# A change to a kernel

A Trainium2 kernel in raw Bass. Each change is traced through the code before it is run; then its result is given, and at the end why.

## The inputs

The reference program's inputs, by name, type and shape:

~~~text
x: float32 [3125, 256]
src: int32 [50000]
dst: int32 [50000]
L0_gnn_W_in: float32 [256, 256]
L0_gnn_b_in: float32 [256]
L0_gnn_W_out: float32 [256, 256]
L0_gnn_b_out: float32 [256]
L1_gnn_W0: float32 [256, 256]
L1_gnn_att_src0: float32 [1, 8, 32]
L1_gnn_att_dst0: float32 [1, 8, 32]
L1_gnn_b0: float32 [256]
L1_gnn_W1: float32 [64, 256]
L1_gnn_att_src1: float32 [1, 1, 64]
L1_gnn_att_dst1: float32 [1, 1, 64]
L1_gnn_b1: float32 [64]
L2_gnn_W: float32 [256, 256]
L2_gnn_att_src: float32 [4, 64]
L2_gnn_att_dst: float32 [4, 64]
L2_gnn_bias: float32 [256]
L3_gnn_weight: float32 [256, 256]
L3_gnn_attn_l: float32 [4, 64]
L3_gnn_attn_r: float32 [4, 64]
~~~

## The kernel

This version passes the check below. Parts that the changes do not touch are left out, as marked.

~~~python
import concourse.bass as bass
from concourse import mybir
from contextlib import ExitStack
F32 = mybir.dt.float32
I32 = mybir.dt.int32
BF16 = mybir.dt.bfloat16
ALU = mybir.AluOpType
ACT = mybir.ActivationFunctionType
AX = mybir.AxisListType
DVE_ENGINE = mybir.EngineType.DVE
PE_ENGINE = mybir.EngineType.PE
N, D, E = 3125, 256, 50000
P = 128
NT = -(-N // P)
NPAD = NT * P
NLAST = N - (NT - 1) * P
ET = -(-E // P)
STEPS = ET + NT - 1
HALF = 4
RING = 8
OHR = 4
# ... lines 22 to 25 left out
TG = -(-ET // P)
PADF = 4096.0
# ... lines 28 to 34 stand in the diff
KSTEPS = 6
BIG = 3.0e38
EPS_LN = 1e-5
CH = 5
def gnn_kernel(nc, x_in, src_in, dst_in, win, b_in, wout, b_out, w0, as0, ad0, b0,
               w2, as2, ad2, b2, w3, al3, ar3, out):
    ctx = ExitStack()
    with ctx:
        def sb(name, shape, dt=F32):
            return ctx.enter_context(nc.sbuf_tensor(name, shape, dt))
# ... lines 45 to 47 left out
        def sem(name):
            s = nc.alloc_semaphore(name=name)
            phase_sems.append(s)
            return s
        def end_phase():
            nc.clear_and_free_semaphores(phase_sems)
            nc.all_engine_barrier()
            phase_sems.clear()
        def dram(name, shape, dt=F32):
            return nc.dram_tensor(name, shape, dt, kind="Internal").ap()
        t_term = dram("t_term", (NPAD, D))
        t_h1 = dram("t_h1", (NPAD, D + 8))
        t_h2 = dram("t_h2", (NPAD, D + 4))
        t_h3 = dram("t_h3", (NPAD, D + 4))
        t_as1 = dram("t_as1", (NPAD, 8))
        t_as2 = dram("t_as2", (NPAD, 4))
        t_al3 = dram("t_al3", (NPAD, 4))
        t_mx1 = dram("t_mx1", (P * RUN, 8))
        t_mx2 = dram("t_mx2", (P * RUN, 4))
        def rows(t):
            return t.rearrange("(b p) d -> p b d", p=P)
        x = sb("x", [P, NT, D])
        feat = sb("feat", [P, NT * SW])
        acc = sb("acc", [P, NT * SW])
# ... lines 72 to 78 stand in the diff
        msg_flat = sb("msg_flat", [P, RING * HALF * SW])
# ... lines 80 to 92 stand in the diff
        score_tab = sb("score_tab", [P, NT * MAXH])
        run_place = sb("run_place", [P, RUNPAD])
        run_tile = sb("run_tile", [P, RUNPAD])
        small_ring = sb("small_ring", [P, MAXPC * MAXH])
# ... lines 97 to 101 left out
        head_src = sb("head_src", [P, NT], I32)
        head_dst = sb("head_dst", [P, NT], I32)
# ... lines 104 to 107 left out
        stat = sb("stat", [P, 4, NT])
        kinv = sb("kinv", [P, KSTEPS])
        ident = sb("ident", [P, P])
# ... lines 111 to 115 left out
        psum_a = pb("psum_a", [P, 4, 512])
        psum_t = pb("psum_t", [P, 2, 512])
        psum_tb = psum_t[:, :, :].bitcast(BF16)
        psum_e = pb("psum_e", [P, 2, 512])
# ... lines 120 to 143 left out
        v_loaded = sem("v_loaded")
# ... lines 145 to 153 left out
        w_copied = sem("w_copied")
        tables_ready = sem("tables_ready")
        with nc.Block() as block:
            @block.sync
            def _(sp):
                sp.wait_ge(pads_set, 5)
                for k, a in enumerate((src_in, dst_in)):
                    full = (TG - 1) * P
# ... lines 162 to 174 left out
                sp.dma_start(prev_i[0:1, 1:RUN], dst_in[0:RUN - 1].rearrange("(p e) -> p e", p=1)).then_inc(runs_loaded, 16)
                sp.dma_start(prev_i[1:P - 1, :], dst_in[RUN - 1:whole - 1].rearrange("(p e) -> p e", e=RUN)).then_inc(runs_loaded, 16)
                sp.dma_start(prev_i[P - 1:P, 0:RLAST], dst_in[whole - 1:E - 1].rearrange("(p e) -> p e", p=1)).then_inc(runs_loaded, 16)
            @block.scalar
            def _(act):
                act.dma_start(wraw[:, 0, :, :], win.rearrange("(k p) n -> p k n", p=P)).then_inc(w_loaded, 16)
                act.dma_start(wraw[:, 1, :, :], wout.rearrange("(k p) n -> p k n", p=P)).then_inc(w_loaded, 16)
                act.dma_start(wraw[:, 2, :, :], w0.rearrange("(k p) n -> p k n", p=P)).then_inc(w_loaded, 16)
# ... lines 183 to 190 stand in the diff
                    act.dma_start(att[:, k, :], a.rearrange("(a n) -> a n", a=1).to_broadcast([P, D])).then_inc(v_loaded, 16)
                act.wait_ge(x_loaded, 32)
# ... lines 193 to 199 stand in the diff
                nc.gpsimd.memset(raw_i[:, 1, :, :], int(PADF)).then_inc(pads_set, 1)
# ... lines 201 to 203 left out
                nc.gpsimd.memset(ident[:, :], 0.0).then_inc(pool_step, 1)
                nc.gpsimd.memset(lower[:, :], 1.0).then_inc(pool_step, 1)
                nc.gpsimd.memset(ones[:, :], 1.0).then_inc(pool_step, 1)
                nc.gpsimd.memset(acc[:, 2048:2048 + 2 * SPAD], 0.0).then_inc(pool_step, 1)
# ... lines 208 to 214 left out
            def _(pe):
                pe.wait_ge(consts_set, 2)
                pe.wait_ge(w_loaded, 48)
                for w in range(3):
                    for k in range(2):
                        for j in range(2):
                            last = nc.tensor.transpose(psum_a[:, w, k * D + j * P:k * D + (j + 1) * P],
# ... lines 222 to 231 left out
            def _(dve):
                done = [0]
                def link(ins):
                    done[0] += 1
                    ins.then_inc(setup_chain, 1)
                    dve.wait_ge(setup_chain, done[0])
# ... lines 238 to 278 left out
                link(V.tensor_scalar(run_cut[:, :], run_cut[:, :], -BIG, None, ALU.mult))
                link(V.tensor_scalar(part_i, run_src[:, :], P - 1, None, ALU.bitwise_and))
                link(V.tensor_copy(run_place[:, :], part_i))
# ... lines 282 to 288 stand in the diff
        def split_thirds(link, V, value, parts):
            for i in range(3):
# ... lines 291 to 339 stand in the diff
            fetched = [sem(f"{name}_fetched{a}") for a in range(RING)]
            idx_copied = sem(name + "_e_idx_copied")
            gate = sem(name + "_e_gate")
# ... lines 343 to 351 left out
            chain = sem(name + "_e_chain")
# ... lines 353 to 378 left out
            with nc.Block() as block:
                if not heads:
                    @block.sync
                    def _(sp):
                        def one(r):
                            for c in range(EC):
                                sp.wait_ge(term_ready, r * EC + c + 1)
                                sp.dma_start(rows(table)[:, c * CH:(c + 1) * CH, :],
                                             feat3[:, c * CH:(c + 1) * CH, 0:D]).then_inc(table_ready, 16)
                        loop_passes(sp, one)
                        sp.wait_ge(table_ready, 16 * EC * passes)
# ... lines 390 to 417 left out
                    def turn(g, a):
                        pe.wait_ge(oh_ready, g + 1)
                        for k in range(HALF):
                            last = nc.tensor.transpose(psum_tb[:, a % 2, k * P:(k + 1) * P], onehot_b(a % OHR, k), ident_b[:, :])
                        last.then_inc(t_done, 1)
# ... lines 423 to 475 left out
                    def copy_turned(g, a):
                        act.wait_ge(t_done, g + 1)
                        nc.scalar.copy(onehot_t[:, a % 2, :, :].rearrange("p k e -> p (k e)"),
                                       psum_tb[:, a % 2, 0:HALF * P]).then_inc(oht_ready, 1)
                    def exp(g, a):
                        act.wait_ge(z_ready, g + 1)
                        nc.scalar.activation(msg[:, a * HALF:(a + 1) * HALF, D:D + heads], z[:, a % 2, :, 0:heads],
                                             ACT.Exp).then_inc(w_ready, 1)
# ... lines 484 to 505 left out
                def _(dve):
# ... lines 507 to 536 left out
                    def one(r):
# ... lines 538 to 579 left out
                        V.tensor_scalar(invdeg[:, :], invdeg[:, :], kinv[:, bass.ds(r, 1)], None, ALU.mult).then_inc(chain, 1)
                        dve.wait_ge(chain, r * ECH + 4)
                        for c in range(EC):
                            b = slice(c * CH, (c + 1) * CH)
                            V.tensor_tensor(feat3[:, b, 0:D], acc3[:, b, 0:D],
                                            invdeg[:, b].unsqueeze(2).to_broadcast([P, CH, D]), ALU.mult).then_inc(term_ready, 1)
                        dve.wait_ge(term_ready, r * EC + EC)
                        V.tensor_tensor(total[:, :, :], total[:, :, :], feat3[:, :, 0:D], ALU.add).then_inc(total_added, 1)
                        dve.wait_ge(table_ready, (r * EC + EC) * 16)
# ... lines 589 to 741 stand in the diff
            pool_from = groups * HALF
            fetched = [sem(f"{name}_mf{a}") for a in range(2)]
            idx_copied = sem(name + "_m_idx")
            gate = sem(name + "_m_gate")
            gate_dve = sem(name + "_m_gate_dve")
# ... lines 747 to 756 left out
            chain = sem(name + "_m_chain")
            scanned = sem(name + "_m_scanned")
            turned = sem(name + "_m_turned")
# ... lines 760 to 772 left out
            QN = NT * nh
# ... lines 774 to 783 left out
            with nc.Block() as block:
# ... lines 785 to 808 left out
                def _(sp):
                    sp.wait_ge(scores_ready, 1)
                    sp.dma_start(t_mx.rearrange("(p j) h -> p (j h)", p=P), scan_s).then_inc(stored, 16)
                    sp.wait_ge(stored, 16)
                @block.tensor
                def _(pe):
                    def turn(g, a):
                        pe.wait_ge(oh_ready, g + 1)
                        for k in range(HALF):
                            last = nc.tensor.transpose(psum_tb[:, a % 2, k * P:(k + 1) * P], onehot_b(a, k), ident_b[:, :])
                        last.then_inc(t_done, 1)
# ... lines 820 to 845 left out
                def _(act):
                    def copy_turned(g, a):
                        act.wait_ge(t_done, g + 1)
                        nc.scalar.copy(onehot_tb[:, a % 2, 0:HALF * P],
                                       psum_tb[:, a % 2, 0:HALF * P]).then_inc(oht_ready, 1)
                    def group(g, a, first):
                        act.wait_ge(spread, g + 2)
                        copy_turned(g + AHEAD, (a + AHEAD) % OHR)
                    copy_turned(0, 0)
                    copy_turned(1, 1)
                    act.wait_ge(spread, 1)
                    copy_turned(2, 2)
                    loop_groups(act, group)
                    act.wait_ge(asked, 1)
                    nc.scalar.activation(wself[:, :, 0:nh], wself[:, :, 0:nh], ACT.Exp).then_inc(answered, 1)
                @block.vector
                def _(dve):
                    V = nc.vector
                    n = [0]
                    def link(ins):
                        n[0] += 1
                        ins.then_inc(chain, 1)
                        dve.wait_ge(chain, n[0])
# ... lines 869 to 872 left out
                    def group(g, a, first):
# ... lines 874 to 884 left out
                        for j in range(2):
                            q3 = ohq[:, b, 2 * j:2 * j + 2, :].unsqueeze(3).to_broadcast([P, 2, NT, nh])
                            V.tensor_tensor(sel[:, b, 2 * j:2 * j + 2, :].rearrange("p k (q h) -> p k q h", h=nh),
                                            psum_a[:, 2 * b + j, 0:2 * QN].rearrange("p (k q h) -> p k q h", k=2, h=nh),
                                            q3, ALU.mult).then_inc(picked if j else picked_half, 1)
                        dve.wait_ge(picked_half, g + 1)
# ... lines 891 to 896 stand in the diff
                    make_onehot(0, 0)
# ... lines 898 to 902 left out
                    for h in range(nh):
                        V.tensor_tensor_scan(scan3[:, :, h], run_cut[:, :], edge3[:, 0:RUN, h], -BIG,
                                             ALU.add, ALU.max).then_inc(chain, 1)
# ... lines 906 to 940 left out
        def last_edges():
            chain = sem("le_chain")
            summed = sem("le_summed")
            with nc.Block() as block:
                @block.tensor
                def _(pe):
                    nc.tensor.matmul(psum_a[:, 0, 0:NT], lower[:, :], deg[:, :], start=True, stop=True).then_inc(summed, 1)
                    nc.tensor.matmul(psum_a[:, 1, 0:NT], ones[:, :], deg[:, :], start=True, stop=True).then_inc(summed, 1)
                @block.vector
                def _(dve):
                    V = nc.vector
                    n = [0]
                    def link(ins):
                        n[0] += 1
                        ins.then_inc(chain, 1)
                        dve.wait_ge(chain, n[0])
# ... lines 957 to 959 left out
                    link(V.tensor_tensor_scan(stat[:, 0, :], stat[:, 3, :], stat[:, 1, :], 0.0, ALU.add, ALU.add))
                    link(V.tensor_tensor(stat[:, 0, :], stat[:, 0, :], stat[:, 3, :], ALU.subtract))
                    link(V.tensor_tensor(stat[:, 0, :], stat[:, 0, :], psum_a[:, 0, 0:NT], ALU.add))
                    link(V.tensor_scalar(stat[:, 0, :], stat[:, 0, :], -1.0, 0.0, ALU.add, ALU.max))
                    link(V.tensor_copy(last_edge[:, :], stat[:, 0, :]))
# ... lines 965 to 1012 stand in the diff
        'L2_gnn_bias', 'L3_gnn_weight', 'L3_gnn_attn_l', 'L3_gnn_attn_r']
# ... lines 1014 to 1030 left out
~~~

## The check

Each version is built for the chip and then run in the instruction-level simulator with its race detector on. The run must end, and the outputs must be finite and agree with the reference within bounds. A version can fail by a data race, a semaphore race, a deadlock, NaN or inf, wrong values, a read of memory that it has not written, or a refusal by the build. The simulator fills memory that was never written with NaN and refuses most reads of bytes that still belong to an earlier tile.

## Change 1, to the kernel above

~~~diff
--- before.py
+++ after.py
@@ -28,7 +28,7 @@
 RUN = -(-E // P)
 RUNPAD = -(-RUN // 8) * 8
 PTURNS = 4
-MAXPC = 34
+MAXPC = 38
 RLAST = E - (P - 1) * RUN
 MAXH = 8
 SW = D + 2 * MAXH
@@ -72,7 +72,7 @@
         total = sb("total", [P, NT, D])
         feat3 = feat[:, :].rearrange("p (b w) -> p b w", w=SW)
         acc3 = acc[:, :].rearrange("p (b w) -> p b w", w=SW)
-        weights = sb("weights", [P, 5, 2, D])
+        weights = sb("weights", [P, 5, 2, SW])
         wraw = sb("wraw", [P, 3, 2, D])
         bias = sb("bias", [P, 4, D])
         att = sb("att", [P, 6, D])
@@ -80,13 +80,21 @@
         msg = msg_flat[:, :].rearrange("p (s w) -> p s w", w=SW)
         tmp = msg_flat[:, 0:NT * D]
         tmp3 = tmp.rearrange("p (b d) -> p b d", d=D)
+        xs = msg_flat[:, NT * D:(NT + CH) * D].rearrange("p (t d) -> p t d", d=D)
         onehot = sb("onehot", [P, OHR, HALF, P])
+        xt = onehot[:, :, :, :].rearrange("p s k e -> p (s k e)")[:, 0:CH * D].rearrange(
+            "p (t d) -> p t d", d=D)
         onehot_t = sb("onehot_t", [P, 2, HALF, P])
         onehot_tb = onehot_t[:, :, :, :].rearrange("p s k e -> p s (k e)").bitcast(BF16)
         z = sb("z", [P, 2, HALF, MAXH])
         node_ad = sb("node_ad", [P, NT * 2 * MAXH])
         node_ad3 = node_ad[:, :].rearrange("p (b w) -> p b w", w=2 * MAXH)
         score_tab_b = sb("score_tab_b", [P, 3, NT * MAXH], BF16)
+        norm_part = sb("norm_part", [P, CH, 6])
+        mean_var = sb("mean_var", [P, CH, 2])
+        rstd = sb("rstd", [P, CH])
+        shift = sb("shift", [P, CH])
+        rden = sb("rden", [P, CH, MAXH])
         wself = sb("wself", [P, NT, MAXH])
         mx = sb("mx", [P, NT, MAXH])
         idx_ring = sb("idx_ring", [P, max(RING * HALF, MAXPC)], I32)
@@ -183,8 +191,8 @@
                 act.wait_ge(pads_set, 5)
                 act.dma_start(x[:, 0:NT - 1, :], x_in[0:(NT - 1) * P, :].rearrange("(b p) d -> p b d", p=P)).then_inc(x_loaded, 16)
                 act.dma_start(x[0:NLAST, NT - 1, :], x_in[(NT - 1) * P:N, :]).then_inc(x_loaded, 16)
-                act.dma_start(weights[:, 3, :, :], w2.rearrange("(k p) n -> p k n", p=P)).then_inc(v_loaded, 16)
-                act.dma_start(weights[:, 4, :, :], w3.rearrange("(k p) n -> p k n", p=P)).then_inc(v_loaded, 16)
+                act.dma_start(weights[:, 3, :, 0:D], w2.rearrange("(k p) n -> p k n", p=P)).then_inc(v_loaded, 16)
+                act.dma_start(weights[:, 4, :, 0:D], w3.rearrange("(k p) n -> p k n", p=P)).then_inc(v_loaded, 16)
                 for k, a in enumerate((b_in, b_out, b0, b2)):
                     act.dma_start(bias[:, k, :], a.rearrange("(a n) -> a n", a=1).to_broadcast([P, D])).then_inc(v_loaded, 16)
                 for k, a in enumerate((as0, ad0, as2, ad2, al3, ar3)):
@@ -193,7 +201,7 @@
                 act.wait_ge(v_loaded, 192)
                 for w in range(3):
                     act.wait_ge(w_turned, w + 1)
-                    nc.scalar.copy(weights[:, w, :, :], psum_a[:, w, :].rearrange("p (k n) -> p k n", k=2)).then_inc(w_copied, 1)
+                    nc.scalar.copy(weights[:, w, :, 0:D], psum_a[:, w, :].rearrange("p (k n) -> p k n", k=2)).then_inc(w_copied, 1)
             @block.gpsimd
             def _(pool):
                 nc.gpsimd.memset(raw_i[:, 0, :, :], 0).then_inc(pads_set, 1)
@@ -282,7 +290,7 @@
                 link(V.tensor_copy(run_tile[:, :], run_src[:, :]))
                 link(V.tensor_tensor(run_tile[:, :], run_tile[:, :], run_place[:, :], ALU.subtract))
                 link(V.tensor_scalar(run_tile[:, :], run_tile[:, :], 1.0 / P, None, ALU.mult))
-                V.memset(acc[:, 0:16], 0.0).then_inc(tables_ready, 1)
+                V.memset(weights[:, :, :, D:SW], 0.0).then_inc(tables_ready, 1)
                 dve.wait_ge(tables_ready, 1)
         def onehot_b(slot, k):
             return onehot[:, slot, k, :].bitcast(BF16)[:, 1:2 * P:2]
@@ -291,49 +299,244 @@
                 link(V.tensor_copy(parts[i], value))
                 if i < 2:
                     link(V.tensor_tensor(value, value, parts[i], ALU.subtract))
-        def project(name, source, w):
-            staged = sem(name + "_staged")
+        def transposed_at(t):
+            return (psum_t if t % 4 < 2 else psum_e)[:, t % 2, 0:D]
+        def product_at(t, width):
+            return psum_a[:, t % 4, 0:width]
+        def linker(eng, chain, c, per_chunk):
+            n = [0]
+            def link(ins):
+                n[0] += 1
+                assert n[0] <= per_chunk
+                ins.then_inc(chain, 1)
+                eng.wait_ge(chain, c * per_chunk + n[0])
+            return link
+        def norm_sums(dve, link, gate, y_tile):
+            V = nc.vector
+            dve.sem_inc(gate, 1)
+            for t in range(CH - 1):
+                V.bn_stats(norm_part[:, t, :], y_tile(t))
+            link(V.bn_stats(norm_part[:, CH - 1, :], y_tile(CH - 1)))
+            dve.sem_inc(gate, 1)
+            for t in range(CH - 1):
+                V.bn_aggr(mean_var[:, t, :], norm_part[:, t, :])
+            link(V.bn_aggr(mean_var[:, CH - 1, :], norm_part[:, CH - 1, :]))
+        def advance(name, kind, w, heads_in=0, heads_out=0, bias_row=0, t_feat=None, t_score=None, score_at=D):
+            norm = kind in ("plain", "elu", "relu")
+            sums = kind in ("elu", "relu")
+            width = SW if norm else D
+            NC = NT // CH
+            xs_ready = sem(name + "_xs_ready")
             turned = sem(name + "_turned")
-            copied = sem(name + "_copied")
+            xt_ready = sem(name + "_xt_ready")
             product = sem(name + "_product")
+            drained = sem(name + "_drained")
+            kept = sem(name + "_kept")
+            stats_ready = sem(name + "_stats_ready")
+            var_ready = sem(name + "_var_ready")
+            root_done = sem(name + "_root_done")
+            branch_ready = sem(name + "_branch_ready")
+            biased = sem(name + "_biased")
+            exp_done = sem(name + "_exp_done")
+            silu_done = sem(name + "_silu_done")
+            chain = sem(name + "_chain")
+            chain_sum = sem(name + "_chain_sum")
             stored = sem(name + "_stored")
-            gate = sem(name + "_gate")
-            stage = acc[:, 0:CH * D]
-            xt = acc[:, CH * D:2 * CH * D]
-            turn = psum_t[:, :, :].rearrange("p a b -> p (a b)")
-            prod = psum_a[:, :, :].rearrange("p a b -> p (a b)")[:, 0:CH * D]
-            src_flat = source[:, :, :].rearrange("p b d -> p (b d)")
-            turn_e = psum_e[:, 0, 0:D]
+            gate_act = sem(name + "_gate_act")
+            gate_dve = sem(name + "_gate_dve")
+            gate_pool = sem(name + "_gate_pool")
+            def chunk(t3, c):
+                return t3[:, bass.ds(c * CH, CH), 0:D]
+            def tile(t3, c, t, n=D):
+                return t3[:, bass.ds(c * CH + t, 1), 0:n].rearrange("p b d -> p (b d)")
             with nc.Block() as block:
+                @block.tensor
+                def _(pe):
+                    with pe.Fori(0, NC) as c:
+                        def turn(t):
+                            pe.wait_ge(xs_ready, c * CH + t + 1)
+                            for k in range(2):
+                                last = nc.tensor.transpose(transposed_at(t)[:, k * P:(k + 1) * P],
+                                                           xs[:, t, k * P:(k + 1) * P], ident[:, :])
+                            last.then_inc(turned, 1)
+                        def multiply(t):
+                            pe.wait_ge(xt_ready, c * CH + t + 1)
+                            if t == 0:
+                                pe.wait_ge(drained, c * CH + CH)
+                            elif t == 4:
+                                pe.wait_ge(drained, c * CH + CH + 1)
+                            for k in range(2):
+                                last = nc.tensor.matmul(product_at(t, width), xt[:, t, k * P:(k + 1) * P],
+                                                        weights[:, w, k, 0:width], start=(k == 0), stop=(k == 1))
+                            last.then_inc(product, 1)
+                        turn(0)
+                        for t in range(1, CH):
+                            turn(t)
+                            multiply(t - 1)
+                        multiply(CH - 1)
                 @block.scalar
                 def _(act):
-                    with act.Fori(0, NT // CH) as c:
-                        nc.scalar.copy(stage, src_flat[:, bass.ds(c * (CH * D), CH * D)]).then_inc(staged, 1)
-                        act.wait_ge(turned, c + 1)
-                        nc.scalar.copy(xt[:, 0:4 * D], turn).then_inc(copied, 1)
-                        nc.scalar.copy(xt[:, 4 * D:5 * D], turn_e).then_inc(copied, 1)
-                        act.wait_ge(product, c + 1)
-                        act.sem_inc(gate, 1)
+                    def fill(c, t):
+                        if norm:
+                            if t == 0:
+                                act.wait_ge(var_ready, c + 1)
+                                nc.scalar.activation(rstd[:, :], rstd[:, :], ACT.Sqrt).then_inc(root_done, 1)
+                                act.wait_ge(stats_ready, c + 1)
+                                act.wait_ge(kept, c + 1)
+                                act.sem_inc(gate_act, 1)
+                            nc.scalar.activation(xs[:, t, :], tile(total, c, t), ACT.Identity,
+                                                 bias=shift[:, t:t + 1], scale=rstd[:, t:t + 1]).then_inc(xs_ready, 1)
+                        else:
+                            nc.scalar.copy(xs[:, t, :], tile(x if kind == "in" else total, c, t)).then_inc(xs_ready, 1)
+                    def copy_turned(c, t):
+                        act.wait_ge(turned, c * CH + t + 1)
+                        if not norm:
+                            act.wait_ge(drained, c * CH + t + 1)
+                        act.sem_inc(gate_act, 1)
+                        nc.scalar.copy(xt[:, t, :], transposed_at(t)).then_inc(xt_ready, 1)
+                    def drain(c, t):
+                        act.wait_ge(product, c * CH + t + 1)
+                        act.sem_inc(gate_act, 1)
+                        nc.scalar.copy(tile(feat3, c, t, SW), product_at(t, SW)).then_inc(drained, 1)
+                    def exp(c):
+                        if norm:
+                            act.wait_ge(biased, c + 1)
+                        else:
+                            act.wait_ge(drained, (c + 1) * CH + CH)
+                        act.sem_inc(gate_act, 1)
+                        nc.scalar.activation(chunk(tmp3, c), chunk(total, c), ACT.Exp,
+                                             scale=1.0 if norm else -1.0).then_inc(exp_done, 1)
+                    def one(c, exp_between=False):
+                        for t in range(CH + 2):
+                            if t < CH:
+                                fill(c, t)
+                            if 1 <= t <= CH:
+                                copy_turned(c, t - 1)
+                            if norm and t >= 2:
+                                drain(c, t - 2)
+                            if exp_between and t == 2:
+                                exp(c - 1)
+                    if norm:
+                        act.sem_inc(drained, CH)
+                    if kind == "elu":
+                        exp(0)
+                        with act.Fori(0, NC - 1) as c:
+                            exp(c + 1)
+                            one(c)
+                        one(NC - 1)
+                    elif kind == "in":
+                        one(0)
+                        with act.Fori(1, NC) as c:
+                            one(c, True)
+                        exp(NC - 1)
+                    else:
+                        with act.Fori(0, NC) as c:
+                            one(c)
+                if norm:
+                    @block.gpsimd
+                    def _(pool):
+                        def add_bias(c):
+                            pool.wait_ge(branch_ready, c + 1)
+                            pool.sem_inc(gate_pool, 1)
+                            nc.gpsimd.tensor_tensor(chunk(total, c), chunk(total, c),
+                                                    bias[:, bias_row, :].unsqueeze(1).to_broadcast([P, CH, D]),
+                                                    ALU.add).then_inc(biased, 1)
+                        def keep(c):
+                            pool.wait_ge(xs_ready, c * CH + CH)
+                            pool.sem_inc(gate_pool, 1)
+                            nc.gpsimd.tensor_copy(chunk(x, c), xs[:, :, :]).then_inc(kept, 1)
+                        pool.sem_inc(kept, 1)
+                        if sums:
+                            add_bias(0)
+                            with pool.Fori(0, NC - 1) as c:
+                                add_bias(c + 1)
+                                keep(c)
+                            keep(NC - 1)
+                        else:
+                            with pool.Fori(0, NC) as c:
+                                keep(c)
+                if norm or kind == "in":
+                    @block.sync
+                    def _(sp):
+                        with sp.Fori(0, NC) as c:
+                            if norm:
+                                sp.wait_ge(drained, c * CH + 2 * CH)
+                                sp.dma_start(rows(t_feat)[:, bass.ds(c * CH, CH), :],
+                                             feat3[:, bass.ds(c * CH, CH), 0:D + heads_out]).then_inc(stored, 16)
+                                sp.dma_start(rows(t_score)[:, bass.ds(c * CH, CH), :],
+                                             feat3[:, bass.ds(c * CH, CH), score_at:score_at + heads_out]).then_inc(stored, 16)
+                            else:
+                                sp.wait_ge(silu_done, c + 1)
+                                sp.dma_start(rows(t_feat)[:, bass.ds(c * CH, CH), :], chunk(total, c)).then_inc(stored, 16)
+                        sp.wait_ge(stored, NC * 16 * (2 if norm else 1))
+                @block.vector
+                def _(dve):
+                    V = nc.vector
+                    def drain_biased(c):
                         for t in range(CH):
-                            nc.scalar.copy(feat[:, bass.ds(c * (CH * SW) + t * SW, D)],
-                                           prod[:, t * D:(t + 1) * D]).then_inc(stored, 1)
-                @block.tensor
-                def _(pe):
-                    with pe.Fori(0, NT // CH) as c:
-                        pe.wait_ge(staged, c + 1)
+                            dve.wait_ge(product, c * CH + t + 1)
+                            V.tensor_tensor(tile(total, c, t), product_at(t, D), bias[:, bias_row, :],
+                                            ALU.add).then_inc(drained, 1)
+                    def silu(c):
+                        link = linker(dve, chain, c, 2)
+                        dve.wait_ge(exp_done, c + 1)
+                        link(V.tensor_scalar(chunk(tmp3, c), chunk(tmp3, c), 1.0, None, ALU.add))
+                        dve.sem_inc(gate_dve, 1)
+                        link(V.reciprocal(chunk(tmp3, c), chunk(tmp3, c)))
+                        V.tensor_tensor(chunk(total, c), chunk(total, c), chunk(tmp3, c), ALU.mult).then_inc(silu_done, 1)
+                    def make_branch(c):
+                        link = linker(dve, chain_sum, c, 3)
+                        r = rden[:, :, 0:heads_in]
+                        link(V.tensor_scalar(r, acc3[:, bass.ds(c * CH, CH), D:D + heads_in], 1e-16, None, ALU.add))
+                        link(V.reciprocal(r, r))
                         for t in range(CH):
-                            for k in range(2):
-                                at = (2 * t + k) * P
-                                o = turn[:, at:at + P] if t < 4 else turn_e[:, at - 8 * P:at - 7 * P]
-                                last = nc.tensor.transpose(o, stage[:, at:at + P], ident[:, :])
-                        last.then_inc(turned, 1)
-                        pe.wait_ge(copied, c * 2 + 2)
-                        for t in range(CH):
-                            for k in range(2):
-                                last = nc.tensor.matmul(prod[:, t * D:(t + 1) * D], xt[:, (2 * t + k) * P:(2 * t + k + 1) * P],
-                                                        weights[:, w, k, :], start=(k == 0), stop=(k == 1))
-                        last.then_inc(product, 1)
-                        pe.wait_ge(stored, c * CH + CH)
+                            ins = V.tensor_tensor(tile(total, c, t).rearrange("p (h f) -> p h f", h=heads_in),
+                                                  tile(acc3, c, t).rearrange("p (h f) -> p h f", h=heads_in),
+                                                  rden[:, t, 0:heads_in].unsqueeze(2).to_broadcast([P, heads_in, D // heads_in]), ALU.mult)
+                        link(ins)
+                        dve.sem_inc(branch_ready, 1)
+                    def add_and_measure(c):
+                        link = linker(dve, chain, c, {"plain": 5, "relu": 5, "elu": 7}[kind])
+                        y, xc = chunk(total, c), chunk(x, c)
+                        if kind == "elu":
+                            dve.wait_ge(exp_done, c + 1)
+                            link(V.tensor_scalar(chunk(tmp3, c), chunk(tmp3, c), 1.0, -1.0, ALU.min, ALU.add))
+                            link(V.scalar_tensor_tensor(out=y, in0=y, scalar=0.0, in1=chunk(tmp3, c),
+                                                        op0=ALU.max, op1=ALU.add))
+                            link(V.tensor_tensor(y, y, xc, ALU.add))
+                        elif kind == "relu":
+                            dve.wait_ge(biased, c + 1)
+                            link(V.scalar_tensor_tensor(out=y, in0=y, scalar=0.0, in1=xc, op0=ALU.max, op1=ALU.add))
+                        else:
+                            link(V.tensor_tensor(y, y, xc, ALU.add))
+                        norm_sums(dve, link, gate_dve, lambda t: tile(total, c, t))
+                        dve.wait_ge(kept, c + 1)
+                        V.tensor_scalar(rstd[:, :], mean_var[:, :, 1], EPS_LN, None, ALU.add).then_inc(var_ready, 1)
+                        dve.wait_ge(root_done, c + 1)
+                        link(V.reciprocal(rstd[:, :], rstd[:, :]))
+                        link(V.scalar_tensor_tensor(out=shift[:, :], in0=mean_var[:, :, 0], scalar=-1.0, in1=rstd[:, :],
+                                                    op0=ALU.mult, op1=ALU.mult))
+                        dve.sem_inc(stats_ready, 1)
+                    if not norm:
+                        dve.sem_inc(drained, CH)
+                    if kind == "in":
+                        drain_biased(0)
+                        with dve.Fori(1, NC) as c:
+                            silu(c - 1)
+                            drain_biased(c)
+                        silu(NC - 1)
+                    elif kind == "out":
+                        with dve.Fori(0, NC) as c:
+                            drain_biased(c)
+                    elif sums:
+                        make_branch(0)
+                        with dve.Fori(0, NC - 1) as c:
+                            make_branch(c + 1)
+                            add_and_measure(c)
+                        add_and_measure(NC - 1)
+                    else:
+                        with dve.Fori(0, NC) as c:
+                            add_and_measure(c)
         def edge_pass(name, table, heads, passes):
             width = D + heads if heads else D
             W = D + heads if heads else D + 1
@@ -589,153 +792,10 @@
                         dve.wait_ge(total_added, r + 1)
                     loop_passes(dve, one)
         end_phase()
-        project("in", x, 0)
-        end_phase()
-        c0 = sem("c0")
-        e0_ready = sem("e0_ready")
-        e0_done = sem("e0_done")
-        h0_ready = sem("h0_ready")
-        h0_stored = sem("h0_stored")
-        with nc.Block() as block:
-            @block.vector
-            def _(dve):
-                V = nc.vector
-                V.tensor_tensor(feat3[:, :, 0:D], feat3[:, :, 0:D],
-                                bias[:, 0, :].unsqueeze(1).to_broadcast([P, NT, D]), ALU.add).then_inc(e0_ready, 1)
-                dve.wait_ge(e0_done, 1)
-                V.tensor_scalar(tmp, tmp, 1.0, None, ALU.add).then_inc(c0, 1)
-                dve.wait_ge(c0, 1)
-                V.reciprocal(tmp, tmp).then_inc(c0, 1)
-                dve.wait_ge(c0, 2)
-                V.tensor_tensor(total[:, :, :], feat3[:, :, 0:D], tmp3, ALU.mult).then_inc(h0_ready, 1)
-            @block.scalar
-            def _(act):
-                act.wait_ge(e0_ready, 1)
-                nc.scalar.activation(tmp3, feat3[:, :, 0:D], ACT.Exp, scale=-1.0).then_inc(e0_done, 1)
-            @block.sync
-            def _(sp):
-                sp.wait_ge(h0_ready, 1)
-                sp.dma_start(rows(t_term), total[:, :, :]).then_inc(h0_stored, 16)
-                sp.wait_ge(h0_stored, 16)
+        advance("in", "in", 0, t_feat=t_term)
         end_phase()
         edge_pass("diffuse", t_term, 0, KSTEPS)
         end_phase()
-        def norm_steps(link, ask_act, y):
-            V = nc.vector
-            link(V.tensor_reduce(stat[:, 0, :], y, AX.X, ALU.add))
-            link(V.tensor_scalar(stat[:, 1, :], stat[:, 0, :], 1.0 / D, None, ALU.mult))
-            ask_act(V.tensor_tensor(y, y, stat[:, 1, :].unsqueeze(2).to_broadcast([P, NT, D]), ALU.subtract))
-            link(V.tensor_reduce(stat[:, 2, :], tmp3, AX.X, ALU.add))
-            ask_act(V.tensor_scalar(stat[:, 3, :], stat[:, 2, :], 1.0 / D, EPS_LN, ALU.mult, ALU.add))
-            link(V.reciprocal(stat[:, 0, :], stat[:, 3, :]))
-            link(V.tensor_tensor(x[:, :, :], y, stat[:, 0, :].unsqueeze(2).to_broadcast([P, NT, D]), ALU.mult))
-        def finish(name, kind, nh=0, bias_row=0):
-            chain = sem(name + "_chain")
-            asked = sem(name + "_asked")
-            answered = sem(name + "_answered")
-            stored = sem(name + "_stored")
-            with nc.Block() as block:
-                @block.vector
-                def _(dve):
-                    V = nc.vector
-                    n = [0, 0]
-                    def link(ins):
-                        n[0] += 1
-                        ins.then_inc(chain, 1)
-                        dve.wait_ge(chain, n[0])
-                    def ask_act(ins):
-                        n[1] += 1
-                        ins.then_inc(asked, 1)
-                        dve.wait_ge(answered, n[1])
-                    y = total[:, :, :]
-                    if kind == "linear":
-                        link(V.tensor_tensor(y, feat3[:, :, 0:D], bias[:, 1, :].unsqueeze(1).to_broadcast([P, NT, D]), ALU.add))
-                    elif kind in ("elu", "relu"):
-                        link(V.tensor_scalar(mx[:, :, 0:nh], acc3[:, :, D:D + nh], 1e-16, None, ALU.add))
-                        link(V.reciprocal(mx[:, :, 0:nh], mx[:, :, 0:nh]))
-                        for h in range(nh):
-                            c = D // nh
-                            V.tensor_tensor(y[:, :, h * c:(h + 1) * c], acc3[:, :, h * c:(h + 1) * c],
-                                            mx[:, :, h:h + 1].to_broadcast([P, NT, c]), ALU.mult).then_inc(chain, 1)
-                        n[0] += nh
-                        dve.wait_ge(chain, n[0])
-                        link(V.tensor_tensor(y, y, bias[:, bias_row, :].unsqueeze(1).to_broadcast([P, NT, D]), ALU.add))
-                        if kind == "elu":
-                            ask_act(V.tensor_scalar(tmp3, y, 0.0, None, ALU.min))
-                            link(V.scalar_tensor_tensor(out=y, in0=y, scalar=0.0, in1=tmp3, op0=ALU.max, op1=ALU.add))
-                            link(V.tensor_scalar(y, y, -1.0, None, ALU.add))
-                        else:
-                            link(V.tensor_scalar(y, y, 0.0, None, ALU.max))
-                    else:
-                        zz = mx[:, :, 0:nh]
-                        c = D // nh
-                        link(V.tensor_tensor(zz, zz, acc3[:, :, D:D + nh], ALU.add))
-                        link(V.scalar_tensor_tensor(out=zz, in0=zz, scalar=0.01, in1=zz, op0=ALU.mult, op1=ALU.max))
-                        link(V.tensor_reduce(stat[:, 0, :], zz, AX.X, ALU.max))
-                        ask_act(V.tensor_tensor(zz, zz, stat[:, 0, :].unsqueeze(2).to_broadcast([P, NT, nh]), ALU.subtract))
-                        link(V.tensor_reduce(stat[:, 1, :], zz, AX.X, ALU.add))
-                        link(V.reciprocal(stat[:, 1, :], stat[:, 1, :]))
-                        link(V.tensor_tensor(zz, zz, stat[:, 1, :].unsqueeze(2).to_broadcast([P, NT, nh]), ALU.mult))
-                        for h in range(nh):
-                            V.tensor_tensor(tmp3[:, :, h * c:(h + 1) * c], acc3[:, :, h * c:(h + 1) * c],
-                                            mx[:, :, h:h + 1].to_broadcast([P, NT, c]), ALU.mult).then_inc(chain, 1)
-                        n[0] += nh
-                        dve.wait_ge(chain, n[0])
-                        link(V.tensor_tensor(tmp3[:, :, 0:2 * c], tmp3[:, :, 0:2 * c], tmp3[:, :, 2 * c:4 * c], ALU.add))
-                        link(V.tensor_tensor(tmp3[:, :, 0:c], tmp3[:, :, 0:c], tmp3[:, :, c:2 * c], ALU.add))
-                        link(V.tensor_tensor(y.rearrange("p b (h c) -> p b h c", h=nh),
-                                             x[:, :, :].rearrange("p b (h c) -> p b h c", h=nh),
-                                             tmp3[:, :, 0:c].unsqueeze(2).to_broadcast([P, NT, nh, c]), ALU.add))
-                    if kind != "edges":
-                        link(V.tensor_tensor(y, y, x[:, :, :], ALU.add))
-                    norm_steps(link, ask_act, y)
-                    V.memset(stat[:, 1, :], 0.0).then_inc(asked, 1)
-                @block.scalar
-                def _(act):
-                    k = 0
-                    if kind == "elu":
-                        k += 1
-                        act.wait_ge(asked, k)
-                        nc.scalar.activation(tmp3, tmp3, ACT.Exp).then_inc(answered, 1)
-                    if kind == "edges":
-                        k += 1
-                        act.wait_ge(asked, k)
-                        nc.scalar.activation(mx[:, :, 0:nh], mx[:, :, 0:nh], ACT.Exp).then_inc(answered, 1)
-                    act.wait_ge(asked, k + 1)
-                    nc.scalar.activation(tmp3, total[:, :, :], ACT.Square).then_inc(answered, 1)
-                    act.wait_ge(asked, k + 2)
-                    nc.scalar.activation(stat[:, 3, :], stat[:, 3, :], ACT.Sqrt).then_inc(answered, 1)
-                    if kind == "edges":
-                        act.wait_ge(asked, k + 3)
-                        act.dma_start(out[0:(NT - 1) * P, :].rearrange("(b p) d -> p b d", p=P), x[:, 0:NT - 1, :]).then_inc(stored, 16)
-                        act.dma_start(out[(NT - 1) * P:N, :], x[0:NLAST, NT - 1, :]).then_inc(stored, 16)
-                        act.wait_ge(stored, 32)
-        def coefficients(name, nh, att_s, att_d, t_feat, t_score, right_in_table=False):
-            chain = sem(name + "_cf_chain")
-            ready = sem(name + "_cf_ready")
-            stored = sem(name + "_cf_stored")
-            c = D // nh
-            src_score = mx[:, :, 0:nh]
-            dst_score = node_ad3[:, :, 0:nh]
-            with nc.Block() as block:
-                @block.vector
-                def _(dve):
-                    V = nc.vector
-                    n = [0]
-                    def link(ins):
-                        n[0] += 1
-                        ins.then_inc(chain, 1)
-                        dve.wait_ge(chain, n[0])
-                    for row, sink in ((att_s, src_score), (att_d, dst_score)):
-                        link(V.tensor_tensor(tmp3, feat3[:, :, 0:D], att[:, row, :].unsqueeze(1).to_broadcast([P, NT, D]), ALU.mult))
-                        link(V.tensor_reduce(sink, tmp3.rearrange("p b (h c) -> p b h c", h=nh), AX.X, ALU.add))
-                    V.tensor_copy(feat3[:, :, D:D + nh], dst_score if right_in_table else src_score).then_inc(ready, 1)
-                @block.sync
-                def _(sp):
-                    sp.wait_ge(ready, 1)
-                    sp.dma_start(rows(t_feat), feat3[:, :, 0:D + nh]).then_inc(stored, 16)
-                    sp.dma_start(rows(t_score), mx[:, :, 0:nh]).then_inc(stored, 16)
-                    sp.wait_ge(stored, 32)
         def maxima(name, nh, t_score, t_mx, groups):
             pool_cols = (RUNPAD - groups * HALF) // PTURNS
             assert pool_cols <= MAXPC and groups % OHR == 0
@@ -891,6 +951,7 @@
                         dve.wait_ge(picked, g + 1)
                         V.tensor_reduce(edge3[:, bass.ds(g * HALF, HALF), :],
                                         sel[:, b, :, :].rearrange("p k (q h) -> p k h q", h=nh), AX.X, ALU.add).then_inc(selected, 1)
+                    V.tensor_copy(node_ad3[:, :, 0:nh], feat3[:, :, D + MAXH:D + MAXH + nh])
                     link(V.tensor_copy(tab.rearrange("p (q h) -> p q h", h=nh), src_score))
                     split_thirds(link, V, tab, [score_tab_b[:, j, 0:QN] for j in range(3)])
                     V.memset(stat[:, 3, :], 0.0).then_inc(tab_ready, 1)
@@ -965,48 +1026,115 @@
                     link(V.tensor_scalar(no_edge[:, :], deg[:, :], 0.0, None, ALU.is_gt))
                     link(V.tensor_scalar(no_edge[:, :], no_edge[:, :], 2.0, -1.0, ALU.mult, ALU.add))
                     link(V.tensor_scalar(no_edge[:, :], no_edge[:, :], BIG, None, ALU.mult))
-        project("out", total, 1)
-        end_phase()
-        finish("norm0", "linear")
-        end_phase()
+                    for w, nh, rows_of in ((2, 8, (0, 1)), (3, 4, (2, 3)), (4, 4, (5, 4))):
+                        prod = tmp[:, 0:2 * D].rearrange("p (k d) -> p k d", k=2)
+                        for place, row in enumerate(rows_of):
+                            link(V.tensor_tensor(prod, weights[:, w, :, 0:D],
+                                                 att[:, row, :].unsqueeze(1).to_broadcast([P, 2, D]), ALU.mult))
+                            link(V.tensor_reduce(weights[:, w, :, D + place * MAXH:D + place * MAXH + nh],
+                                                 prod.rearrange("p k (h f) -> p k h f", h=nh), AX.X, ALU.add))
+        def top():
+            got = sem("top_got")
+            asked = sem("top_asked")
+            answered = sem("top_answered")
+            stats_ready = sem("top_stats_ready")
+            var_ready = sem("top_var_ready")
+            root_done = sem("top_root_done")
+            scaled = sem("top_scaled")
+            chain = sem("top_chain")
+            stored = sem("top_stored")
+            gate_act = sem("top_gate_act")
+            gate_dve = sem("top_gate_dve")
+            nh = 4
+            f = D // nh
+            NC = NT // CH
+            with nc.Block() as block:
+                @block.gpsimd
+                def _(pool):
+                    for b in range(NT):
+                        pool.indirect_dma_start(out=acc3[:, b, 0:D + nh], out_offset=None, in_=t_h3[:, :],
+                                                in_offset=bass.IndirectOffsetOnAxis(ap=head_dst[:, b:b + 1], axis=0)).then_inc(got, 16)
+                        pool.indirect_dma_start(out=mx[:, b, 0:nh], out_offset=None, in_=t_al3[:, :],
+                                                in_offset=bass.IndirectOffsetOnAxis(ap=head_src[:, b:b + 1], axis=0)).then_inc(got, 16)
+                    pool.wait_ge(got, 2 * NT * 16)
+                @block.vector
+                def _(dve):
+                    V = nc.vector
+                    for c in range(NC):
+                        link = linker(dve, chain, c, 14)
+                        b = slice(c * CH, (c + 1) * CH)
+                        zz = mx[:, b, 0:nh]
+                        y = total[:, b, :]
+                        top1, sum1 = stat[:, 0, b], stat[:, 1, b]
+                        dve.wait_ge(got, 2 * CH * 16 * (c + 1))
+                        link(V.tensor_tensor(zz, zz, acc3[:, b, D:D + nh], ALU.add))
+                        link(V.scalar_tensor_tensor(out=zz, in0=zz, scalar=0.01, in1=zz, op0=ALU.mult, op1=ALU.max))
+                        link(V.tensor_reduce(top1, zz, AX.X, ALU.max))
+                        V.tensor_tensor(zz, zz, top1.unsqueeze(2).to_broadcast([P, CH, nh]), ALU.subtract).then_inc(asked, 1)
+                        dve.wait_ge(answered, c + 1)
+                        link(V.tensor_reduce(sum1, zz, AX.X, ALU.add))
+                        link(V.reciprocal(sum1, sum1))
+                        link(V.tensor_tensor(zz, zz, sum1.unsqueeze(2).to_broadcast([P, CH, nh]), ALU.mult))
+                        for h in range(nh):
+                            ins = V.tensor_tensor(tmp3[:, b, h * f:(h + 1) * f], acc3[:, b, h * f:(h + 1) * f],
+                                                  mx[:, b, h:h + 1].to_broadcast([P, CH, f]), ALU.mult)
+                        link(ins)
+                        link(V.tensor_tensor(tmp3[:, b, 0:2 * f], tmp3[:, b, 0:2 * f], tmp3[:, b, 2 * f:4 * f], ALU.add))
+                        link(V.tensor_tensor(tmp3[:, b, 0:f], tmp3[:, b, 0:f], tmp3[:, b, f:2 * f], ALU.add))
+                        for h in range(nh):
+                            ins = V.tensor_tensor(y[:, :, h * f:(h + 1) * f], x[:, b, h * f:(h + 1) * f],
+                                                  tmp3[:, b, 0:f], ALU.add)
+                        link(ins)
+                        norm_sums(dve, link, gate_dve, lambda t: total[:, c * CH + t, :])
+                        if c > 0:
+                            dve.wait_ge(scaled, c)
+                        V.tensor_scalar(rstd[:, :], mean_var[:, :, 1], EPS_LN, None, ALU.add).then_inc(var_ready, 1)
+                        dve.wait_ge(root_done, c + 1)
+                        link(V.reciprocal(rstd[:, :], rstd[:, :]))
+                        link(V.scalar_tensor_tensor(out=shift[:, :], in0=mean_var[:, :, 0], scalar=-1.0, in1=rstd[:, :],
+                                                    op0=ALU.mult, op1=ALU.mult))
+                        dve.sem_inc(stats_ready, 1)
+                @block.scalar
+                def _(act):
+                    for c in range(NC):
+                        act.wait_ge(asked, c + 1)
+                        zz = mx[:, c * CH:(c + 1) * CH, 0:nh]
+                        nc.scalar.activation(zz, zz, ACT.Exp).then_inc(answered, 1)
+                        act.wait_ge(var_ready, c + 1)
+                        nc.scalar.activation(rstd[:, :], rstd[:, :], ACT.Sqrt).then_inc(root_done, 1)
+                        act.wait_ge(stats_ready, c + 1)
+                        for t in range(CH):
+                            ins = nc.scalar.activation(x[:, c * CH + t, :], total[:, c * CH + t, :], ACT.Identity,
+                                                       bias=shift[:, t:t + 1], scale=rstd[:, t:t + 1])
+                        ins.then_inc(scaled, 1)
+                @block.sync
+                def _(sp):
+                    for c in range(NC):
+                        sp.wait_ge(scaled, c + 1)
+                        full = CH if c < NC - 1 else CH - 1
+                        sp.dma_start(out[c * CH * P:(c * CH + full) * P, :].rearrange("(b p) d -> p b d", p=P),
+                                     x[:, c * CH:c * CH + full, :]).then_inc(stored, 16)
+                    sp.dma_start(out[(NT - 1) * P:N, :], x[0:NLAST, NT - 1, :]).then_inc(stored, 16)
+                    sp.wait_ge(stored, (NC + 1) * 16)
         last_edges()
         end_phase()
-        project("gat1", x, 2)
-        end_phase()
-        coefficients("gat1", 8, 0, 1, t_h1, t_as1)
-        end_phase()
-        maxima("gat1", 8, t_as1, t_mx1, 64)
+        advance("out", "out", 1, bias_row=1)
+        end_phase()
+        advance("norm0", "plain", 2, heads_out=8, t_feat=t_h1, t_score=t_as1)
+        end_phase()
+        maxima("gat1", 8, t_as1, t_mx1, 60)
         end_phase()
         edge_pass("gat1", t_h1, 8, 1)
         end_phase()
-        finish("norm1", "elu", 8, 2)
-        end_phase()
-        project("gat2", x, 3)
-        end_phase()
-        coefficients("gat2", 4, 2, 3, t_h2, t_as2)
-        end_phase()
-        maxima("gat2", 4, t_as2, t_mx2, 72)
+        advance("norm1", "elu", 3, heads_in=8, heads_out=4, bias_row=2, t_feat=t_h2, t_score=t_as2)
+        end_phase()
+        maxima("gat2", 4, t_as2, t_mx2, 64)
         end_phase()
         edge_pass("gat2", t_h2, 4, 1)
         end_phase()
-        finish("norm2", "relu", 4, 3)
-        end_phase()
-        project("top", x, 4)
-        end_phase()
-        coefficients("top", 4, 4, 5, t_h3, t_al3, right_in_table=True)
-        end_phase()
-        top_got = sem("top_got")
-        with nc.Block() as block:
-            @block.gpsimd
-            def _(pool):
-                for b in range(NT):
-                    pool.indirect_dma_start(out=acc3[:, b, 0:D + 4], out_offset=None, in_=t_h3[:, :],
-                                            in_offset=bass.IndirectOffsetOnAxis(ap=head_dst[:, b:b + 1], axis=0)).then_inc(top_got, 16)
-                    pool.indirect_dma_start(out=mx[:, b, 0:4], out_offset=None, in_=t_al3[:, :],
-                                            in_offset=bass.IndirectOffsetOnAxis(ap=head_src[:, b:b + 1], axis=0)).then_inc(top_got, 16)
-                pool.wait_ge(top_got, 2 * NT * 16)
-        end_phase()
-        finish("norm3", "edges", 4)
+        advance("norm2", "relu", 4, heads_in=4, heads_out=4, bias_row=3, t_feat=t_h3, t_score=t_al3, score_at=D + MAXH)
+        end_phase()
+        top()
         end_phase()
 _INS = ['x', 'src', 'dst', 'L0_gnn_W_in', 'L0_gnn_b_in', 'L0_gnn_W_out', 'L0_gnn_b_out', 'L1_gnn_W0',
         'L1_gnn_att_src0', 'L1_gnn_att_dst0', 'L1_gnn_b0', 'L2_gnn_W', 'L2_gnn_att_src', 'L2_gnn_att_dst',
~~~

### Trace

1. Hunks in order.
   - MAXPC goes 34→38, resizing small_ring and idx_ring.
   - weights rows widen from D=256 to SW=272.
   - xs aliases msg_flat and xt aliases onehot. norm_part, mean_var, rstd, shift and rden are new.
   - The setup DMAs and copies now target columns 0:D, and the setup memset moves from acc[:, 0:16] to weights[..., D:SW].
   - project, finish and coefficients give way to advance: five engines, psum_t/psum_e for transposes, psum_a for products, about twenty semaphores.
   - maxima copies node_ad3 out of feat3.
   - last_edges folds att into weights and now runs before "out".
   - top replaces the last gather and finish, using semaphore got in chunks.
   - The groups arguments become 60 and 64.

2. Sizes. NT=25, CH=5, NC=5. msg_flat has 8·4·272=8704 floats; tmp takes 0:6400 and xs 6400:7680, so they are disjoint. onehot has 2048 floats and xt uses 1280. RUN=391 and RUNPAD=392, so the pool columns are (392−240)/4=38 and (392−256)/4=34, both within MAXPC. Visible SBUF growth is about 1.2 KB; the full sum includes hidden buffers and cannot be formed.

3. Do the score columns of weights hold data before a width-272 matmul reads them? The memset covers all five w, and last_edges writes w=2,3,4 at D and D+8. Only the "norm" kinds use width SW, and they take w=2,3,4 after last_edges. For w=4 the rows (5,4) put ar3 at D for the table and al3 at D+8, matching `score_at=D + MAXH`. This agrees with the removed right_in_table order.

4. PE in advance: could turn(4) overwrite psum_t bank 0 before ACT copies tile 0? multiply(0) precedes turn(4) on the queue and waits `xt_ready` ≥ c·5+1, which is that copy. Products 0 and 4 share psum_a bank 0; `pe.wait_ge(drained, c * CH + CH + 1)` with the initial 5 means tile 0 is drained. At c=2, t=0 the wait is 15, so ten tiles are drained, all of chunks 0 and 1. The readers of a bank have therefore finished before the writer uses it again.

5. ACT reuse of xs and xt. fill(c,t) follows copy_turned(c−1,4), which waited for every transpose of chunk c−1. On the norm path `act.wait_ge(kept, c + 1)` with the initial 1 means keep(c−1) has read xs. xt is rewritten after drain(c−1,t) on the norm path, and after `drained` ≥ c·5+t+1 otherwise. Both imply that the old matmul ended.

6. Deadlock for "in"? At c=1 DVE sits in silu(0) until exp(0), which ACT issues at t=2 after copy_turned(1,0) and copy_turned(1,1). Those need only turn(0), turn(1) and chunk 0 drained. PE issues turn(1) before multiply(0), so ACT gets through. The tail exp(4) waits 30=5+25, which drain_biased(4) supplies.

7. Order for "elu" and "relu". Pool runs add_bias(c+1) then keep(c); DVE runs make_branch(c+1) then add_and_measure(c). add_bias(c+1) needs only make_branch(c+1), and keep(c) needs the fills after the norm of c. ACT's exp(c+1) needs add_bias(c+1), issued before keep(c). No cycle appears for c=0, 2 or 4.

8. Link counts. plain: 1+2+2=5; relu 5; elu 3+2+2=7; make_branch 3; silu 2. Each equals its per_chunk argument. rstd is overwritten only after `dve.wait_ge(kept, c + 1)`, hence after the previous chunk's Identity reads. The unlinked bn_stats ops are followed on the VectorE queue by a linked one; the Trainium skill calls that queue strict FIFO, so the last completion covers them.

9. SP in advance: `stored` collects 10 DMAs (5 for "in") and is waited only at the full total, 160 or 80. No partial count is used.

10. maxima: node_ad3 comes from feat3 columns 264 and up, written by the drains at full SW. The copy sits ahead of linked copies on DVE. What src_score names is in omitted lines, so mx losing its old writer stays undecided.

11. last_edges moved earlier: its tmp and psum_a use conflicts with nothing between barriers, and total is untouched before "out" reads it. The lines filling stat[:, 1] and stat[:, 3] are left out.

12. top, gathers. Pool issues for b=0..24 two indirect DMAs, all `.then_inc(got, 16)`, with no wait between them: 50 transfers on one semaphore. The old code waited once for 2·25·16=800 and then passed a phase end. Now DVE does `dve.wait_ge(got, 2 * CH * 16 * (c + 1))`: 160 at c=0, 480 at c=2, 800 at c=4.

13. Does 160 at c=0 identify the first ten gathers? Pool does not hold back gather 11. The Trainium skill's DMA page says the 16 engines finish independently, each posting +1, and that a wait on a shared semaphore can pass early because a later DMA's completions fill the count. For instance, with nine gathers complete (144) and the tenth at 10, six increments from gather 11 make 160 while six engines' data of the tenth is missing. DVE then reads acc3[:, 4] or mx[:, 4] unlanded.

14. Could a line close this? No per-chunk semaphore and no Pool wait exists; the only `pool.wait_ge(got, 2 * NT * 16)` comes after all issues. Sharing the SWDGE queue does not order these gathers' increments on `got`, since the same page says nothing orders DMAs across engines. The edge passes keep `fetched` as one semaphore per slot, which this loop does not. Only c=4, the full total, is sound.

15. Rest of top: links count 3+3+1+2+1+2+2=14. scaled guards rstd through `dve.wait_ge(scaled, c)`. Output chunks cover 20+4 tiles, and the last DMA covers the remaining 53 rows.

16. Weighing. advance closes throughout on printed waits, and its sizes hold. The standing fault is in top: waits at 160, 320, 480 and 640 can each be met by increments of different in-flight gathers. The early read of acc3 or mx is a consequence of that ambiguous wait, so a semaphore race should be named before a data race. The remaining doubt is whether gathers on a single queue are taken as completing in order.

Verdict before the run: it fails with a semaphore race (chance of passing: 24 in 100).

### Result

The version failed with a semaphore race.

~~~text
SemaphoreRace: DVE (I-14243) waits for semaphore $100 top_got >= 160, which can be met by Pool (I-14091) (incremented it to 16), Pool (I-14094) (incremented it to 32), Pool (I-14097) (incremented it to 48), Pool (I-14100) (incremented it to 64), Pool (I-14103) (incremented it to 80), Pool (I-14106) (incremented it to 96), Pool (I-14109) (incremented it to 112), Pool (I-14112) (incremented it to 128), Pool (I-14115) (incremented it to 144), Pool (I-14118) (incremented it to 160) and also by Pool (I-14133) (incremented it to 240), Pool (I-14136) (incremented it to 256), Pool (I-14139) (incremented it to 272), Pool (I-14142) (incremented it to 288), Pool (I-14145) (incremented it to 304), Pool (I-14148) (incremented it to 320), Pool (I-14151) (incremented it to 336), Pool (I-14154) (incremented it to 352), Pool (I-14157) (incremented it to 368), Pool (I-14160) (incremented it to 384): on ha
~~~

## Trying a fix

Step 13 found this fault: DVE (I-14243) waits for top_got >= 160, counted from Pool (I-14091) to (I-14118), yet gathers (I-14133) to (I-14160) can also meet it; the message is cut. Each chunk needs its own semaphore, which also mends 320, 480 and 640.

~~~diff
--- before.py
+++ after.py
@@ -1035,5 +1035,5 @@
                                                  prod.rearrange("p k (h f) -> p k h f", h=nh), AX.X, ALU.add))
         def top():
-            got = sem("top_got")
+            got = [sem(f"top_got{c}") for c in range(NT // CH)]
             asked = sem("top_asked")
             answered = sem("top_answered")
@@ -1054,8 +1054,9 @@
                     for b in range(NT):
                         pool.indirect_dma_start(out=acc3[:, b, 0:D + nh], out_offset=None, in_=t_h3[:, :],
-                                                in_offset=bass.IndirectOffsetOnAxis(ap=head_dst[:, b:b + 1], axis=0)).then_inc(got, 16)
+                                                in_offset=bass.IndirectOffsetOnAxis(ap=head_dst[:, b:b + 1], axis=0)).then_inc(got[b // CH], 16)
                         pool.indirect_dma_start(out=mx[:, b, 0:nh], out_offset=None, in_=t_al3[:, :],
-                                                in_offset=bass.IndirectOffsetOnAxis(ap=head_src[:, b:b + 1], axis=0)).then_inc(got, 16)
-                    pool.wait_ge(got, 2 * NT * 16)
+                                                in_offset=bass.IndirectOffsetOnAxis(ap=head_src[:, b:b + 1], axis=0)).then_inc(got[b // CH], 16)
+                    for landed in got:
+                        pool.wait_ge(landed, 2 * CH * 16)
                 @block.vector
                 def _(dve):
@@ -1067,5 +1068,5 @@
                         y = total[:, b, :]
                         top1, sum1 = stat[:, 0, b], stat[:, 1, b]
-                        dve.wait_ge(got, 2 * CH * 16 * (c + 1))
+                        dve.wait_ge(got[c], 2 * CH * 16)
                         link(V.tensor_tensor(zz, zz, acc3[:, b, D:D + nh], ALU.add))
                         link(V.scalar_tensor_tensor(out=zz, in0=zz, scalar=0.01, in1=zz, op0=ALU.mult, op1=ALU.max))
~~~

Each of the five semaphores receives exactly ten gathers, 160 increments, so a wait for 160 is a full total that no other chunk can fill. Pool still waits for all fifty gathers. Four more semaphores are allocated, and `top` then holds thirteen, fewer than the names in `advance`. The remaining risk is a second fault later in `top`, which the stop at the first chunk hid; its link counts and the guard on `rstd` hold, so a pass is likely. Chance of passing: 85 in 100.

The patched version passed the check.

The pass confirms that five semaphores, each waited to its full 160, remove the ambiguous counts; it was not run on a chip. The patch cures the fault and keeps the overlap between chunks. The check asks for no other change. One number is wrong: "`top` then holds thirteen". Ten other names plus five gather semaphores make fifteen, still fewer than the nineteen of `advance`.

## Why change 1 failed

The rule comes from the Trainium skill's DMA page: a DMA's engines finish independently, and a wait on a semaphore shared by DMAs in flight can pass on a later one's increments.

The original kernel shared `top_got` among the same 50 gathers, but waited once for `2 * NT * 16`, the full total, and then ended the phase.

A chip could be harmed too: the same page reports stale reads on trn2, in one test program, from this kind of sharing. No chip run is given.

The trace in hindsight. Steps 12 to 14 decided it, and they hold. Step 13 fills the count with part-finished increments, as the DMA page describes, while the message lists whole gathers, and as printed it names the 15th to the 24th rather than the 11th; the cause is the same. One detail of step 13 is loose: its example leaves only `mx[:, 4]`, the tenth gather, unlanded, because `acc3[:, 4]` is the ninth and is complete there.

The result settles the doubt left in step 16: the checker does not take all gathers on one queue as completing in order. It reports the ambiguous wait rather than the unlanded read, as step 16 ranked them.

Steps 10 and 11 left `src_score` and the filling of `stat` open because those lines are left out. The patched version leaves them unchanged and passes.

To carry over. When one wait for all of a set of DMAs is split into per-chunk waits, check whether the DMAs of later chunks can already be in flight on the same semaphore. If they can, and nothing orders their increments after the wait or after the increments that it counts, a partial count names no particular transfers. Then, for example, give each chunk its own semaphore, waited to its full total, or let the issuing engine wait for one chunk's count before it issues the next, which gives up the overlap between the DMAs of different chunks.
